# A change to a kernel

A Trainium2 kernel in raw Bass. Each change is traced through the code before it is run; then its result is given, and at the end why.

## The inputs

The reference program's inputs, by name, type and shape:

~~~text
L0_attn_x: float32 [4, 1024, 128]
L0_attn_W_in: float32 [256, 128]
L0_attn_W_state: float32 [128, 128]
L0_attn_W_dt: float32 [128, 128]
L0_attn_b_dt: float32 [128]
L0_attn_A_log: float32 [128]
L0_attn_W_C: float32 [128, 128]
L0_attn_D: float32 [128]
L0_attn_W_out: float32 [128, 128]
L0_ffn_gate_w: float32 [128, 8]
L0_ffn_gate_b: float32 [8]
L0_ffn_w1: float32 [8, 128, 512]
L0_ffn_b1: float32 [8, 512]
L0_ffn_w2: float32 [8, 512, 128]
L0_ffn_b2: float32 [8, 128]
L0_ffn_ln_g: float32 [128]
L0_ffn_ln_b: float32 [128]
L1_attn_xw: float32 [128]
L1_attn_rW: float32 [128, 128]
L1_attn_kW: float32 [128, 128]
L1_attn_vW: float32 [128, 128]
L1_attn_gW: float32 [128, 128]
L1_attn_r_la: float32 [64, 128]
L1_attn_r_lb: float32 [128, 64]
L1_attn_r_ll: float32 [128]
L1_attn_k_la: float32 [64, 128]
L1_attn_k_lb: float32 [128, 64]
L1_attn_k_ll: float32 [128]
L1_attn_v_la: float32 [64, 128]
L1_attn_v_lb: float32 [128, 64]
L1_attn_v_ll: float32 [128]
L1_attn_g_la: float32 [64, 128]
L1_attn_g_lb: float32 [128, 64]
L1_attn_g_ll: float32 [128]
L1_attn_d_la: float32 [64, 128]
L1_attn_d_lb: float32 [128, 64]
L1_attn_d_ll: float32 [128]
L1_attn_ln_w: float32 [8]
L1_attn_ln_b: float32 [8]
L1_attn_oW: float32 [128, 128]
L1_attn_init_state: float32 [16, 8, 8]
L1_attn_u: float32 [128]
L1_ffn_wg: float32 [8, 128]
L1_ffn_w1: float32 [8, 256, 128]
L1_ffn_w3: float32 [8, 256, 128]
L1_ffn_w2: float32 [8, 128, 256]
~~~

## The kernel

This version passes the check below. Parts that the changes do not touch are left out, as marked.

~~~python
from contextlib import ExitStack
import concourse.bass as bass
from concourse import mybir
F32 = mybir.dt.float32
F32R = mybir.dt.float32r
I32 = mybir.dt.int32
AX = mybir.AxisListType
ALU = mybir.AluOpType
ACT = mybir.ActivationFunctionType
P = 128
D = 128
NB, SEQ = 4, 1024
TOK = NB * SEQ
TILE = 512
SUB = TILE // P
NT = TOK // TILE
PAIRS = NT // 2
E = 8
FF = 512
FI = 256
WIDE = FF + FF // P
assert 2 * FI == FF
HEADS, HD = 16, 8
LORA = 64
EPS = 1e-5
TEMP = 0.9
DT_MAX = 10.0
RATE_EPS = 1e-4
# ... lines 29 to 35 stand in the diff
MOST = max(max(groups) for groups in ALL_PARTS)
BODY = 4
UNROLL = 2
RUN = 4
def tiles_of(groups):
    tiles = [(g * P * TOP + E * (P - 1)) // P for g in groups]
    tiles[-1] += -sum(tiles) % BODY
    return tiles
PLACES = P * max(sum(tiles_of(groups)) for groups in ALL_PARTS)
MOST_TILES = max(max(tiles_of(groups)) for groups in ALL_PARTS)
VECTORS = ["L0_attn_b_dt", "L0_attn_A_log", "L0_attn_D", "L1_attn_xw", "L1_attn_r_ll", "L1_attn_k_ll",
           "L1_attn_v_ll", "L1_attn_g_ll", "L1_attn_d_ll", "L1_attn_u"]
COL = {n: i for i, n in enumerate(VECTORS)}
COL_WG = len(VECTORS)
COL_LNW = COL_WG + E
COL_LNB = COL_LNW + 1
COLS = COL_LNB + 1
SQUARES = ["Wu", "Wgate", "Wstate", "Wdt", "WC", "Wout", "rW", "kW", "vW", "gW", "oW"]
LORAS = "rkvgd"
SQ = {n: i for i, n in enumerate(SQUARES)}
SWAPPED = [3, 4, 2]
LA = {"r": (0, 0), "k": (0, 1), "v": (1, 0), "g": (1, 1), "d": (2, 0)}
class Steps:
    def __init__(self, eng, sem, before, held=None):
        self.eng, self.sem, self.before, self.held, self.n = eng, sem, before, held, 0
    def step(self, ins):
        ins.then_inc(self.sem, 1)
        self.n += 1
    def settle(self):
        self.eng.wait_ge(self.sem, self.before + self.n)
    def settle_apart(self):
        self.settle()
        self.eng.sem_inc(self.held, 1)
class Layer:
    def __init__(self, nc, ctx, name):
        self.nc, self.ctx, self.name, self.sems = nc, ctx, name, []
        ctx.callback(self.clear)
    def sb(self, name, shape, dt=F32):
        return self.ctx.enter_context(self.nc.sbuf_tensor(f"{self.name}_{name}", shape, dt))
    def bank(self, name):
        return self.ctx.enter_context(self.nc.psum_tensor(f"{self.name}_{name}", [P, TILE], F32))
    def sem(self, name):
        self.sems.append(self.nc.alloc_semaphore(name=f"{self.name}_{name}"))
        return self.sems[-1]
    def clear(self):
        self.nc.clear_and_free_semaphores(self.sems)
        self.nc.all_engine_barrier()
def row(ap):
    return ap.rearrange("(a n) -> a n", a=1)
# ... lines 85 to 88 left out
def clear(eng, res, slots_x, p, later):
    tiles = tiles_of(PARTS_OF[("gelu",)][0])
# ... lines 91 to 94 left out
def setup(nc, ins, x, res, ident, slots_x, later):
    with ExitStack() as ctx:
# ... lines 97 to 100 left out
        FIRST = PARTS_OF[("gelu",)][0][0]
# ... lines 102 to 128 left out
def first_loads(sp, ins, x, res, slots_x, later):
    tokens = ins["L0_attn_x"].rearrange("b (g p) d -> p (b g) d", p=P)
    first = PARTS_OF[("gelu",)][0][0]
# ... lines 132 to 170 left out
def attention_weights(nc, L, res, ident, block_diag, attention_in):
# ... lines 172 to 202 left out
    def spreads(dve):
# ... lines 204 to 225 left out
    return {"transposes": transposes, "copies": copies, "rates": rates, "spreads": spreads, "negated": negated, "head_matrices": head_matrices}
def mixture(nc, name, kinds, x, res, ident, slots_x, slots_y, spare, begun=None, prefetch=(), block_diag=None, out=None, start=None):
    STAGES = range(len(kinds))
    PARTITIONS = PARTS_OF[kinds]
# ... lines 230 to 233 left out
    PART_GROUPS = [g for groups in PARTITIONS for g in groups]
# ... lines 235 to 240 left out
    CH = {"gelu": FF // P, "swiglu": FI // P}
    WIDTH = {"gelu": WIDE, "swiglu": FF}
    PREFETCH_FROM = 4
    XT = 3
    QUADS = [g // SUB for g in PART_GROUPS]
    QUAD0 = [sum(QUADS[:p]) for p in range(NPARTS + 1)]
# ... lines 247 to 250 left out
    any_gelu, any_swiglu = "gelu" in kinds, "swiglu" in kinds
    gelu = kinds[0] == "gelu"
# ... lines 253 to 260 left out
    gate_of = {"gelu": res["gate0"][:, :], "swiglu": res["cols"][:, COL_WG:COL_WG + E]}
    base_of = {"gelu": res["e_temp"], "swiglu": res["e_one"]}
    with ExitStack() as ctx:
# ... lines 264 to 335 left out
        early = [unused[0:QUADS[0]], unused[QUADS[0]:]] + [[side] * QUADS[p] for p in ALL[EARLY:]]
# ... lines 337 to 355 left out
        came = [[[L.sem(f"came{p}_{q}_{k}") for k in range(TOP)] for q in range(QUADS[p])] for p in ALL]
# ... lines 357 to 364 left out
        later_weights = attention_weights(nc, L, res, ident, block_diag, begun["attention_in"]) if begun else None
# ... lines 366 to 368 left out
        def run(eng, body, beside, breaks=(), prepare=lambda i, needed: None):
            i = 0
            while i < ITERS:
                n = i
                alone = [0, ITERS - 1, *ITER0[1:-1]]
                while n not in alone and n not in beside and (n == i or n not in breaks):
# ... lines 375 to 386 left out
                else:
                    body(i, i == 0, i == ITERS - 1, beside.get(i, {}), (prepare(i, "gelu" in (now, was)), 0, i % 2), now, was)
                    i += 1
        @block.sync
        def _(sp):
            table_of = {"gelu": res.get("w1"), "swiglu": res["s13"]}
            used_of = {"gelu": hid_ready, "swiglu": h_ready}
# ... lines 394 to 455 left out
        def _(pe):
            def turn_tokens(p, q):
# ... lines 458 to 466 left out
            def logits(p, q):
# ... lines 468 to 489 left out
                pe.wait_ge(hid_ready, s + 1)
                for c in range(FF // P):
                    last = pe.matmul(hb[j][:, c * P:(c + 1) * P], weights[:, j, c * P:(c + 1) * P], xsT[j // SET][:, j % SET, :],
                                     start=True, stop=True)
                last.then_inc(h_ready, 1)
            def second_products(s, j, e, kind):
                pe.wait_ge(hid_ready, s + (1 + BANKS))
                if j % SET == 0:
                    pe.wait_ge(y_done, s + SET)
                r, o = j % RING, ob[j // SET % 2][:, j % SET * D:(j % SET + 1) * D]
                w2 = res["w2" if kind == "gelu" else "s2"][:, :, :].rearrange("p (e c) d -> p e c d", e=E)
                for c in range(CH[kind]):
                    last = pe.matmul(o, hid[:, r, c * P:(c + 1) * P], w2[:, bass.ds(e, 1), c, :].rearrange("p a d -> p (a d)"),
                                     start=c == 0, stop=c == CH[kind] - 1)
                last.then_inc(out_ready, 1)
            def word_of(i, _needed):
                return pe.value_load(words[0:1, bass.ds(i, 1)], min_val=0, max_val=E ** DIGITS - 1)
            def body(i, first, last, beside, ready, now, was):
                word, u, odd = ready
                expert_of = lambda d: pe.snap((word >> (3 * (u * BODY + d))) & (E - 1), min_val=0, max_val=E - 1)
                for j in range(BODY):
                    s = i * BODY + j
                    if j == 0:
                        turn_set(i * 2 + 1, 1, i, odd)
                    first_products(s, j, i)
                    if not (first and j < LAG):
                        second_products(s - LAG, (j - LAG) % BODY, expert_of(j), now if j >= LAG else was)
                    if j == 2 and not last:
                        turn_set(i * 2 + 2, 0, i + 1, 1 - odd)
                    for part in beside.get(j, []):
                        part()
                if first:
                    pe.wait_ge(table_ready, 2)
                if last:
                    for d in range(LAG):
                        second_products(NTILES - LAG + d, BODY - LAG + d, expert_of(BODY + d), now)
            pe.sem_inc(xt_used, XT)
            pe.sem_inc(h_ready, 2 * SET)
            pe.sem_inc(out_ready, RING)
            for p in range(EARLY):
                for q in range(QUADS[p]):
                    turn_tokens(p, q)
                    if q:
                        logits(p, q - 1)
                logits(p, QUADS[p] - 1)
                count_tokens(p)
            pe.wait_ge(table_ready, 1)
            if weights_in:
                pe.wait_ge(weights_in, 48)
# ... lines 539 to 545 stand in the diff
                      ("swiglu",): {1: {2: at(turn_tokens, 2, 0), 3: at(turn_tokens, 2, 1)},
                                    2: {2: at(logits, 2, 0) + at(logits, 2, 1)},
                                    3: {2: at(count_tokens, 2)},
                                    9: {0: at(turn_tokens, 3, 0), 2: at(logits, 3, 0)},
                                    10: {2: at(count_tokens, 3)}},
                      ("gelu", "swiglu"): {0: {2: at(turn_tokens, 2, 0), 3: at(turn_tokens, 2, 1)},
                                           1: {2: at(logits, 2, 0) + at(logits, 2, 1)},
                                           2: {2: at(count_tokens, 2)},
                                           6: {0: at(turn_tokens, 3, 0), 1: at(turn_tokens, 3, 1), 3: at(logits, 3, 0) + at(logits, 3, 1)},
                                           7: {2: at(count_tokens, 3)},
                                           17: {0: at(turn_tokens, 4, 0), 1: at(turn_tokens, 4, 1), 2: at(logits, 4, 0) + at(logits, 4, 1)},
                                           18: {1: at(count_tokens, 4)},
                                           21: {1: at(turn_tokens, 5, 0), 2: at(turn_tokens, 5, 1), 3: at(turn_tokens, 5, 2)},
                                           22: {0: at(logits, 5, 0) + at(logits, 5, 1) + at(logits, 5, 2), 3: at(count_tokens, 5)},
                                           32: {0: at(turn_tokens, 6, 0), 1: at(turn_tokens, 6, 1), 2: at(logits, 6, 0) + at(logits, 6, 1)},
                                           33: {1: at(count_tokens, 6)},
                                           34: {1: at(turn_tokens, 7, 0), 2: at(logits, 7, 0)},
                                           35: {1: at(count_tokens, 7)}}}[kinds]
            run(pe, body, beside,
                {upto(p): (lambda p=p: pe.wait_ge(table_ready, p + 1)) for p in range(1, NPARTS)}, word_of)
            if later_weights:
                pe.wait_ge(hid_ready, NTILES + BANKS)
                pe.wait_ge(set_ready, NTILES // SET + 1)
                later_weights["transposes"](pe, unused)
        @block.scalar
        def _(act):
            def copy_set(k, half):
                act.wait_ge(turned, k + 1)
                act.wait_ge(h_ready, k * SET + SET)
                act.copy(xsT[half][:, :, :], turn[:, 0:SET * P].rearrange("p (j d) -> p j d", j=SET)).then_inc(set_ready, 1)
            def nonlinear(s, j, kind):
                act.wait_ge(h_ready, s + 1 + 2 * SET)
                if kind == "gelu":
                    act.wait_ge(out_ready, s + 1)
                    for c in range(CH[kind]):
                        last = act.activation(hid[:, j % RING, c * P:(c + 1) * P], hb[j][:, c * P:(c + 1) * P], ACT.Gelu,
                                              bias=weights[:, j, FF + c:FF + c + 1])
                    last.then_inc(hid_ready, 1)
                else:
                    act.activation(sil[:, j, :], hb[j][:, 0:FI], ACT.Silu).then_inc(sil_ready, 1)
            def store(k, odd, stage):
                act.wait_ge(y_done, k * SET + 3 * SET)
                at = k - ITER0[stage] * (BODY // SET)
                act.dma_start(slots_y[bass.ds(at * (SET * P), SET * P), :].rearrange("(j p) d -> p j d", p=P), ys[odd][:, :, :])\
                   .then_inc(stored[odd], 16)
            def scale_lower(p, q):
                act.wait_ge(gates_ready, p + 1)
                act.wait_ge(came[p][q][0], 16 * SUB)
                for g in range(q * SUB, (q + 1) * SUB):
                    last = act.activation(back[p][0][:, g, :], back[p][0][:, g, :], ACT.Copy, scale=own[p][:, 0, g:g + 1])
                last.then_inc(lower_scaled, 1)
            def copy_tokens(p, q):
                n = QUAD0[p] + q
                act.wait_ge(xt_ps, n + 1)
                act.wait_ge(xt_used, n + 1)
                act.copy(xT[:, n % XT, :], early[p][q][:, :]).then_inc(xt_copied, 1)
            def body(i, first, last, beside, _ready, now, was):
                for j in range(BODY):
                    s = i * BODY + j
                    if j == 0:
                        copy_set(i * 2 + 1, 1)
                    nonlinear(s, j, now)
                    if j == 2 and not last:
                        copy_set(i * 2 + 2, 0)
                    if (j - LAG) % SET == 0:
                        k = (j - LAG) // SET - 1
                        if not (first and k < 0):
                            store(i * 2 + k, k % 2, kinds.index(was))
                    for part in beside.get(j, []):
                        part()
            act.sem_inc(set_ready, 1)
            if gelu:
                act.sem_inc(hid_ready, BANKS)
            for p in range(EARLY):
                for q in range(QUADS[p]):
                    copy_tokens(p, q)
            nc.scalar.preload_act_table(ACT.Gelu if gelu else ACT.Silu)
# ... lines 623 to 634 stand in the diff
                                    13: {0: at(scale_lower, 0, 0), 1: at(scale_lower, 0, 1)},
                                    18: {3: at(scale_lower, 1, 0)},
                                    19: {1: at(scale_lower, 1, 1), 3: at(scale_lower, 1, 2)}},
                      ("gelu", "swiglu"): {0: {2: at(copy_tokens, 2, 0), 3: at(copy_tokens, 2, 1)},
                                           6: {0: at(copy_tokens, 3, 0), 1: at(copy_tokens, 3, 1)},
                                           12: {1: at(scale_lower, 0, 0)},
                                           15: {0: at(scale_lower, 1, 0)},
                                           16: {3: at(scale_lower, 1, 1)},
                                           17: {0: at(copy_tokens, 4, 0), 1: at(copy_tokens, 4, 1)},
                                           18: {2: at(scale_lower, 1, 2)},
                                           19: {1: at(scale_lower, 2, 0)},
                                           21: {1: at(copy_tokens, 5, 0), 2: at(copy_tokens, 5, 1), 3: at(copy_tokens, 5, 2)},
                                           23: {2: at(scale_lower, 2, 1)},
                                           28: {3: at(scale_lower, 3, 0)},
                                           30: {0: at(scale_lower, 3, 1)},
                                           32: {0: at(copy_tokens, 6, 0), 1: at(copy_tokens, 6, 1)},
                                           33: {0: at(scale_lower, 4, 0)},
                                           34: {1: at(copy_tokens, 7, 0), 2: at(scale_lower, 4, 1)},
                                           40: {1: at(scale_lower, 5, 0)},
                                           41: {3: at(scale_lower, 5, 1)},
                                           43: {1: at(scale_lower, 5, 2)}}}[kinds]
            small = ATTENTION_LOADS
            for n, load in enumerate(prefetch):
                i, j = divmod(n, BODY) if n < small else (-(-small // BODY) + (n - small) // 2, (n - small) % 2 * 2)
                beside.setdefault(PREFETCH_FROM + i, {}).setdefault(j, []).append(lambda load=load: load(act))
# ... lines 660 to 666 stand in the diff
                scale_lower(p, q)
            if later_weights:
                later_weights["rates"](act)
        @block.vector
        def _(dve):
            ch = Steps(dve, chain, 0, held)
            def stats(p):
                if p == 1 and tokens_in:
                    dve.wait_ge(tokens_in, 16)
                if STAGE[p]:
                    dve.wait_ge(combined, (GROUP0[p] + PART_GROUPS[p]) // SUB)
                for g in range(PART_GROUPS[p]):
                    last = dve.bn_stats(st[:, COL0[p] + g, :], x[:, GROUP0[p] + g, :])
                ch.step(last)
                ch.settle()
                for g in range(COL0[p], COL0[p] + PART_GROUPS[p]):
                    last = dve.bn_aggr(mv[:, g, :], st[:, g, :])
                ch.step(last)
                ch.settle()
                dve.tensor_scalar(group(ve, p), mv[:, COL0[p]:COL0[p] + PART_GROUPS[p], 1], EPS, None, ALU.add).then_inc(var_ready, 1)
            def normalise(p):
                dve.wait_ge(rstd_ready, p + 1)
                for q in range(QUADS[p]):
                    for g in range(q * SUB, (q + 1) * SUB):
                        col = COL0[p] + g
                        last = dve.tensor_scalar(tokens[p][:, g, :], x[:, GROUP0[p] + g, :], mv[:, col, 0:1], rstd[:, col:col + 1], ALU.subtract, ALU.mult)
                    last.then_inc(xn_ready, 1)
            def route(p):
                dve.wait_ge(xt_used, QUAD0[p + 1] + XT)
                lg_ps = counts[p][:, 0:CW[p]].rearrange("p (g e) -> p g e", e=E)
                if KIND[p] == "gelu":
                    ch.step(dve.tensor_tensor(lg[p][:, :, :], lg_ps, res["gate_bias"][:, :].rearrange("p (a e) -> p a e", a=1)
                                              .broadcast_to([P, PART_GROUPS[p], E]), ALU.add))
                else:
                    ch.step(dve.tensor_copy(lg[p][:, :, :], lg_ps))
                ch.settle()
                for g in range(PART_GROUPS[p]):
                    last = dve.max(top[p][:, g, :], lg[p][:, g, :])
                ch.step(last)
                ch.settle()
                dve.tensor_tensor(diff[p][:, :], top[p][:, :, 1], top[p][:, :, 0], ALU.subtract).then_inc(diff_ready, 1)
                ch.step(dve.tensor_copy(res["replace"][:, GROUP0[p]:GROUP0[p] + PART_GROUPS[p], 0:TOP], top[p][:, :, 0:TOP]))
                ch.settle()
                for g in range(PART_GROUPS[p]):
                    last = dve.match_replace(cut[p][:, g, :], res["replace"][:, GROUP0[p] + g, :], lg[p][:, g, :], -BIG)
                ch.step(last)
                ch.settle()
                dve.tensor_tensor(mask[p][:, :, :], cut[p][:, :, :], lg[p][:, :, :], ALU.not_equal).then_inc(mask_ready, 1)
# ... lines 715 to 794 left out
            def multiply(s, j):
                dve.wait_ge(sil_ready, s + (1 - TILE0[kinds.index("swiglu") * PARTS]))
# ... lines 797 to 812 left out
            def body(i, first, last, beside, ready, now, was):
                experts, u, _odd = ready
                for j in range(BODY):
                    s = i * BODY + j
                    if now == "swiglu":
# ... lines 818 to 821 left out
                    for part in beside.get(j, []):
# ... lines 823 to 828 left out
            def combine(p, q):
                gs = range(q * SUB, (q + 1) * SUB)
                y = back[p]
                dve.wait_ge(came[p][q][1], 16 * SUB)
                dve.wait_ge(lower_scaled, QUAD0[p] + q + 1)
                for g in gs:
                    last = dve.scalar_tensor_tensor(y[0][:, g, :], y[1][:, g, :], own[p][:, 1, g:g + 1], y[0][:, g, :], ALU.mult, ALU.add)
                ch.step(last)
                ch.settle()
                wide = slice(q * SUB, (q + 1) * SUB)
                if KIND[p] == "swiglu":
                    xt = x[:, GROUP0[p] + q * SUB:GROUP0[p] + (q + 1) * SUB, :]
                    dve.scalar_tensor_tensor(xt, y[0][:, wide, :], 0.5, xt, ALU.mult, ALU.add).then_inc(combined, 1)
            def norm(p, q):
                if KIND[p] == "swiglu":
                    return
                gs = range(q * SUB, (q + 1) * SUB)
                wide = slice(q * SUB, (q + 1) * SUB)
                y = back[p]
                for g in gs:
                    last = dve.bn_stats(st2[p][:, g, :], y[0][:, g, :])
                ch.step(last)
                ch.settle()
                for g in gs:
                    last = dve.bn_aggr(mv2[p][:, g, :], st2[p][:, g, :])
                ch.step(last)
                ch.settle()
                dve.tensor_scalar(ve2[p][:, wide], mv2[p][:, wide, 1], EPS, None, ALU.add).then_inc(var2, 1)
                for g in gs:
                    last = dve.scalar_tensor_tensor(y[1][:, g, :], y[0][:, g, :], mv2[p][:, g, 0:1], res["post_g"][:, :], ALU.subtract, ALU.mult)
                ch.step(last)
            def finish(p, q):
                if KIND[p] == "swiglu":
                    return
                gs = range(q * SUB, (q + 1) * SUB)
                y = back[p]
                dve.wait_ge(rstd2_ready, QUAD0[p] + q + 1)
                ch.settle()
                dve.wait_ge(shifted, QUAD0[p] + q + 1)
                for g in gs:
                    xg = x[:, GROUP0[p] + g, :]
                    last = dve.scalar_tensor_tensor(xg, y[1][:, g, :], rstd2[p][:, g:g + 1], xg, ALU.mult, ALU.add)
                last.then_inc(combined, 1)
            dve.sem_inc(y_done, 2 * SET)
            for k in range(2):
                dve.sem_inc(stored[k], 16)
            if not gelu:
                dve.sem_inc(hid_ready, BANKS)
            dve.memset(expert[:, :], 0.0)
            stats(0)
            normalise(0)
            stats(1)
            route(0)
            places(0)
            normalise(1)
            table(0)
            stats(2)
            route(1)
            places(1)
            table(1)
            if gelu:
                normalise(2)
                stats(3)
            at = lambda f, *a: [lambda: f(*a)]
            beside = {("gelu",): {2: {0: at(route, 2)},
                                  3: {0: at(places, 2), 2: at(table, 2)},
                                  5: {0: at(normalise, 3), 2: at(gates, 0)},
                                  7: {0: at(route, 3)},
                                  8: {0: at(places, 3), 2: at(table, 3)},
# ... lines 898 to 908 stand in the diff
                                    4: {0: at(places, 2), 2: at(table, 2)},
                                    5: {2: at(gates, 0)},
                                    6: {0: at(stats, 3)},
                                    7: {0: at(gates, 1)},
                                    8: {0: at(normalise, 3)},
                                    10: {0: at(route, 3)},
                                    11: {0: at(places, 3), 2: at(table, 3)},
                                    12: {0: at(gates, 2)},
                                    13: {1: at(combine, 0, 0), 2: at(combine, 0, 1)},
                                    15: {0: at(gates, 3)},
                                    19: {0: at(combine, 1, 0), 2: at(combine, 1, 1)},
                                    20: {0: at(combine, 1, 2)}},
                      ("gelu", "swiglu"): {2: {0: at(route, 2)},
                                           3: {0: at(places, 2), 2: at(table, 2)},
                                           5: {0: at(normalise, 3), 2: at(gates, 0)},
                                           7: {0: at(route, 3)},
                                           8: {0: at(places, 3), 2: at(table, 3)},
                                           9: {0: at(gates, 1)},
                                           11: {0: at(gates, 2)},
                                           12: {2: at(combine, 0, 0), 3: at(norm, 0, 0)},
                                           13: {0: at(gates, 3)},
                                           14: {1: at(finish, 0, 0)},
                                           15: {1: at(combine, 1, 0) + at(norm, 1, 0), 3: at(finish, 1, 0)},
                                           16: {0: at(stats, 4), 3: at(normalise, 4)},
                                           17: {0: at(combine, 1, 1) + at(norm, 1, 1), 3: at(route, 4)},
                                           18: {0: at(finish, 1, 1), 1: at(places, 4), 3: at(combine, 1, 2) + at(norm, 1, 2)},
                                           19: {0: at(table, 4), 2: at(combine, 2, 0) + at(norm, 2, 0)},
                                           20: {1: at(finish, 1, 2), 2: at(finish, 2, 0), 3: at(stats, 5)},
                                           21: {0: at(normalise, 5)},
                                           22: {1: at(route, 5)},
                                           23: {0: at(places, 5), 2: at(table, 5), 3: at(combine, 2, 1) + at(norm, 2, 1)},
                                           24: {1: at(gates, 4)},
                                           25: {2: at(finish, 2, 1)},
                                           28: {2: at(gates, 5)},
                                           29: {0: at(combine, 3, 0) + at(norm, 3, 0)},
                                           30: {1: at(combine, 3, 1) + at(norm, 3, 1), 3: at(finish, 3, 0)},
                                           31: {0: at(stats, 6), 1: at(finish, 3, 1), 3: at(normalise, 6)},
                                           32: {1: at(stats, 7), 3: at(route, 6)},
                                           33: {1: at(normalise, 7), 2: at(places, 6), 3: at(combine, 4, 0)},
                                           34: {0: at(table, 6), 2: at(combine, 4, 1), 3: at(route, 7)},
                                           35: {2: at(places, 7)},
                                           36: {0: at(table, 7)},
                                           37: {3: at(gates, 6)},
                                           38: {2: at(gates, 7)},
                                           40: {2: at(combine, 5, 0)},
                                           42: {0: at(combine, 5, 1)},
                                           43: {2: at(combine, 5, 2)}}}[kinds]
            if gelu:
                dve.wait_ge(table_ready, 1)
                if bias_in:
                    dve.wait_ge(bias_in, 16)
                dve.sem_inc(held, 1)
            if later_weights:
                beside[20] = {1: at(later_weights["spreads"], dve)}
            with_words = [p for p in range(1, min(NPARTS, PARTS + 1))] if gelu else []
            run(dve, body, beside, {upto(p): (lambda p=p: await_table(p)) for p in with_words}, experts_of)
            if both:
                for p, q in ((6, 0), (6, 1), (7, 0)):
                    combine(p, q)
# ... lines 968 to 980 stand in the diff
            else:
                for p, q in ((2, 0), (2, 1), (3, 0)):
                    combine(p, q)
        @block.gpsimd
        def _(pool):
            def power(p):
                pool.wait_ge(var_ready, p + 1)
                pool.tensor_tensor(group(rstd, p), group(ve, p), res["neg_half"][:, 0:PART_GROUPS[p]], ALU.pow).then_inc(rstd_ready, 1)
            def gate_power(p):
                pool.wait_ge(diff_ready, p + 1)
                pool.tensor_tensor(e2[p][:, :], base_of[KIND[p]][:, 0:PART_GROUPS[p]], diff[p][:, :], ALU.pow).then_inc(e2_ready, 1)
            rests, shifts = Steps(pool, rested, 0), Steps(pool, shifted, 0)
            def shift():
                xt = x[:, shifts.n * SUB:(shifts.n + 1) * SUB, :]
                shifts.step(pool.tensor_tensor(xt, xt, res["post_b"][:, :].rearrange("p (a d) -> p a d", a=1).broadcast_to([P, SUB, D]), ALU.add))
                shifts.settle()
            def rest(shifting=False):
                if gelu and shifting and shifts.n < GROUPS // SUB:
                    shift()
                    return
                rests.step(pool.tensor_tensor(pause[:, :], res["ones"][:, 0:SUB], res["neg_half"][:, 0:SUB], ALU.add))
                rests.settle()
            def send(p, groups=None):
                pool.wait_ge(index_ready, p + 1)
                if begun:
                    pool.wait_ge(begun[f"slots_zeroed{p}"], 16)
                for g in groups or range(PART_GROUPS[p]):
                    for k in range(TOP):
                        n = g * TOP + k
                        if p and n and n % RUN == 0:
                            rest(shifting=p == PARTS - 1)
                        pool.indirect_dma_start(slots_x[:, :], bass.IndirectOffsetOnAxis(index[p][:, k, g:g + 1], 0),
                                                tokens[p][:, g, :], None).then_inc(sent[p], 16)
            def fetch(p, q, beside_products=True, choices=range(TOP)):
                for k in choices:
                    for g in range(q * SUB, (q + 1) * SUB):
                        if beside_products and g % RUN == 0:
                            rest(shifting=p == 1)
                        pool.indirect_dma_start(back[p][k][:, g, :], None, slots_y[0:(SLOT0[p] + PART_TILES[p]) * P, :],
                                                bass.IndirectOffsetOnAxis(index[p][:, k, g:g + 1], 0)).then_inc(came[p][q][k], 16)
            def final_power(p, q):
                if KIND[p] == "gelu":
                    pool.wait_ge(var2, QUAD0[p] + q + 1)
                    wide = slice(q * SUB, (q + 1) * SUB)
                    pool.tensor_tensor(rstd2[p][:, wide], ve2[p][:, wide], res["neg_half"][:, wide], ALU.pow).then_inc(rstd2_ready, 1)
            def await_sets(sets):
                pool.wait_ge(stored[0], (sets + 1) // 2 * 16 + 16)
                pool.wait_ge(stored[1], sets // 2 * 16 + 16)
# ... lines 1029 to 1042 left out
            for q in range(QUADS[0]):
                fetch(0, q)
# ... lines 1045 to 1049 left out
            if both:
                final_power(0, 0)
                fetch(1, 0)
                fetch(1, 1, choices=[0])
                final_power(1, 0)
                fetch(1, 1, choices=[1])
                power(4)
                fetch(1, 2, choices=[0])
                final_power(1, 1)
                fetch(1, 2, choices=[1])
                for p in range(PARTS):
                    pool.wait_ge(sent[p], SENT[p])
                await_sets(-(-TILE0[3] // SET))
                fetch(2, 0)
                send(4, range(0, 4))
                final_power(1, 2)
                final_power(2, 0)
                send(4, range(4, 6))
                power(5)
                send(4, range(6, 8))
                gate_power(4)
                fetch(2, 1)
                send(5, range(0, 4))
                final_power(2, 1)
                send(5, range(4, 12))
                gate_power(5)
                await_sets(TILE0[4] // SET)
                fetch(3, 0)
                fetch(3, 1)
                final_power(3, 0)
                final_power(3, 1)
                power(6)
                for p in (4, 5):
                    pool.wait_ge(sent[p], SENT[p])
                await_sets(-(-TILE0[5] // SET))
                fetch(4, 0)
                power(7)
                fetch(4, 1)
                send(6)
                gate_power(6)
                send(7)
                gate_power(7)
                await_sets(-(-TILE0[6] // SET))
                for q in range(QUADS[5]):
                    fetch(5, q)
                for p in (6, 7):
                    pool.wait_ge(sent[p], SENT[p])
                await_sets(-(-TILE0[7] // SET))
                fetch(6, 0)
                fetch(6, 1, beside_products=False)
# ... lines 1100 to 1123 stand in the diff
    PAIRS = [range(b, b + 2) for b in range(0, NB, 2)]
    col = lambda n: res["cols"][:, COL[n]:COL[n] + 1]
    w = lambda n: res["sqT"][:, SQ[n], :]
    with ExitStack() as ctx:
        L = Layer(nc, ctx, "ssm")
        per_batch = lambda n, shape=(P, TILE): [L.sb(f"{n}{b}", list(shape)) for b in range(NB)]
        xn = per_batch("xn", (P, SUB, D))
        xT, u, sg, ab, dt, nbt = (per_batch(n) for n in ("xT", "u", "sg", "ab", "dt", "nbt"))
        shift = per_batch("shift", (P, SUB))
        h = ab
        carry = per_batch("carry", (P, 1))
        per_step = lambda n, *shape: [per_batch(f"{n}{k}_", (P, *shape)) for k in range(STEPS_OF_TIME)]
        st, mv, ve, rstd = per_step("st", SUB, 6), per_step("mv", SUB, 2), per_step("ve", SUB), per_step("rstd", SUB)
        bank_a = [L.bank(f"bank_a{b}") for b in range(NB)]
        bank_b = [L.bank(f"bank_b{b}") for b in range(NB)]
        names = ("var_ready", "rstd_ready", "xn_ready", "xt_ps", "xt_ready", "ug_ready", "u_ready", "tanh_done", "sg_done",
                 "dt_ready", "bt_ready", "abs_done", "exp_done", "ln_done", "max_done", "dt_done", "decay_done",
                 "scan_done", "y_ready", "gated", "z_ready", "out_ready", "added", "chain")
        (var_ready, rstd_ready, xn_ready, xt_ps, xt_ready, ug_ready, u_ready, tanh_done, sg_done, dt_ready, bt_ready,
         abs_done, exp_done, ln_done, max_done, dt_done, decay_done, scan_done, y_ready, gated, z_ready, out_ready,
         added, chain) = (L.sem(n) for n in names)
        shift_ready = L.sem("shift_ready")
        weights_turned, weights_copied = L.sem("weights_turned"), L.sem("weights_copied")
        weights = []
        for half, raw in enumerate(("raw_s1", "raw_s3")):
            for k in range(0, E * FI // P, 4):
                e = slice(k * P // FI, (k + 4) * P // FI)
                weights.append(([res[raw][:, k + j, :] for j in range(4)], res["s13"][:, e, half * FI:(half + 1) * FI]))
        for k in range(0, E * FI // P, 4):
            weights.append(([res["raw_s2"][:, (k + j) // 2, ((k + j) % 2) * P:((k + j) % 2 + 1) * P] for j in range(4)],
                            res["s2"][:, k:k + 4, :]))
        banks = bank_a + bank_b
        block = ctx.enter_context(nc.Block())
        @block.tensor
        def _(pe):
            pe.wait_ge(swiglu_in, 16 * 3 * QUARTERS)
            for n, (srcs, _dst) in enumerate(weights):
                if n >= len(banks):
                    pe.wait_ge(weights_copied, n - len(banks) + 1)
                for j, src in enumerate(srcs):
                    last = pe.transpose(banks[n % len(banks)][:, j * P:(j + 1) * P], src, ident[:, :])
                last.then_inc(weights_turned, 1)
            pe.wait_ge(weights_copied, len(weights))
            with pe.Fori(0, STEPS_OF_TIME) as k:
                c = k * NB
                for b in range(NB):
                    pe.wait_ge(xn_ready, c + b + 1)
                    for s in range(SUB):
                        last = pe.transpose(bank_a[b][:, s * P:(s + 1) * P], xn[b][:, s, :], ident[:, :])
# ... lines 1173 to 1616 left out
def build(nc, ins, out, layers=6):
    with ExitStack() as ctx:
# ... lines 1619 to 1636 left out
        with ExitStack() as raw:
# ... lines 1638 to 1643 left out
            with ExitStack() as first:
# ... lines 1645 to 1657 left out
                if layers > 2:
                    mixture(nc, "gelu1", ("gelu", "swiglu"), x, res, ident, slots_x, slots_y, idle)
            if layers > 4:
                receptance(nc, x, res, ident, block_diag)
            if layers > 5:
                mixture(nc, "swiglu1", ("swiglu",), x, res, ident, slots_x, slots_y, idle, out=out)
# ... lines 1664 to 1690 left out
~~~

## The check

Each version is built for the chip and then run in the instruction-level simulator with its race detector on. The run must end, and the outputs must be finite and agree with the reference within bounds. A version can fail by a data race, a semaphore race, a deadlock, NaN or inf, wrong values, a read of memory that it has not written, or a refusal by the build. The simulator fills memory that was never written with NaN and refuses most reads of bytes that still belong to an earlier tile.

## Change 1, to the kernel above

~~~diff
--- before.py
+++ after.py
@@ -29,7 +29,7 @@
 BIG = 3.0e38
 TOP = 2
 GROUPS = TOK // P
-PARTS_OF = {("gelu",): ((4, 12, 12, 4),), ("swiglu",): ((8, 12, 8, 4),), ("gelu", "swiglu"): ((4, 12, 8, 8), (8, 12, 8, 4))}
+PARTS_OF = {("gelu",): ((8, 12, 8, 4),), ("swiglu",): ((8, 12, 8, 4),), ("gelu", "swiglu"): ((4, 12, 8, 8), (8, 12, 8, 4))}
 PARTS = 4
 EARLY = 2
 ALL_PARTS = [groups for stages in PARTS_OF.values() for groups in stages]
@@ -539,7 +539,7 @@
             turn_set(0, 0, 0, 0)
             at = lambda f, *a: [lambda: f(*a)]
             beside = {("gelu",): {0: {2: at(turn_tokens, 2, 0), 3: at(turn_tokens, 2, 1)},
-                                  1: {0: at(turn_tokens, 2, 2), 2: at(logits, 2, 0) + at(logits, 2, 1) + at(logits, 2, 2)},
+                                  1: {2: at(logits, 2, 0) + at(logits, 2, 1)},
                                   2: {2: at(count_tokens, 2)},
                                   6: {0: at(turn_tokens, 3, 0), 2: at(logits, 3, 0)},
                                   7: {2: at(count_tokens, 3)}},
@@ -623,12 +623,12 @@
             copy_set(0, 0)
             at = lambda f, *a: [lambda: f(*a)]
             beside = {("gelu",): {0: {2: at(copy_tokens, 2, 0), 3: at(copy_tokens, 2, 1)},
-                                  1: {0: at(copy_tokens, 2, 2)},
                                   6: {0: at(copy_tokens, 3, 0)},
                                   12: {1: at(scale_lower, 0, 0)},
-                                  16: {1: at(scale_lower, 1, 0)},
-                                  17: {1: at(scale_lower, 1, 1)},
-                                  18: {1: at(scale_lower, 1, 2)},
+                                  13: {1: at(scale_lower, 0, 1)},
+                                  17: {1: at(scale_lower, 1, 0)},
+                                  18: {1: at(scale_lower, 1, 1)},
+                                  20: {1: at(scale_lower, 1, 2)},
                                   22: {1: at(scale_lower, 2, 0)}},
                       ("swiglu",): {1: {2: at(copy_tokens, 2, 0), 3: at(copy_tokens, 2, 1)},
                                     9: {0: at(copy_tokens, 3, 0)},
@@ -660,7 +660,7 @@
             run(act, body, beside)
             for k in range(NTILES // SET - LAG, NTILES // SET):
                 store(k, k % 2, len(kinds) - 1)
-            for p, q in {("gelu",): ((2, 1), (2, 2), (3, 0)), ("swiglu",): ((2, 0), (2, 1), (3, 0)),
+            for p, q in {("gelu",): ((2, 1), (3, 0)), ("swiglu",): ((2, 0), (2, 1), (3, 0)),
                          ("gelu", "swiglu"): ((6, 0), (6, 1), (7, 0))}[kinds]:
                 if later_weights and p == 3:
                     later_weights["copies"](act, unused)
@@ -898,11 +898,13 @@
                                   9: {0: at(gates, 1)},
                                   11: {0: at(gates, 2)},
                                   12: {2: at(combine, 0, 0), 3: at(norm, 0, 0)},
+                                  13: {2: at(combine, 0, 1), 3: at(norm, 0, 1)},
                                   14: {0: at(gates, 3)},
-                                  16: {0: at(finish, 0, 0), 2: at(combine, 1, 0), 3: at(norm, 1, 0)},
-                                  17: {0: at(finish, 1, 0), 2: at(combine, 1, 1), 3: at(norm, 1, 1)},
-                                  18: {0: at(finish, 1, 1), 2: at(combine, 1, 2), 3: at(norm, 1, 2)},
-                                  19: {0: at(finish, 1, 2)},
+                                  16: {0: at(finish, 0, 0), 2: at(finish, 0, 1)},
+                                  17: {2: at(combine, 1, 0), 3: at(norm, 1, 0)},
+                                  18: {2: at(combine, 1, 1), 3: at(norm, 1, 1)},
+                                  20: {2: at(combine, 1, 2), 3: at(norm, 1, 2)},
+                                  21: {0: at(finish, 1, 0), 2: at(finish, 1, 1)},
                                   22: {2: at(combine, 2, 0), 3: at(norm, 2, 0)}},
                       ("swiglu",): {1: {0: at(normalise, 2)},
                                     3: {0: at(route, 2)},
@@ -968,13 +970,11 @@
             elif gelu:
                 combine(2, 1)
                 norm(2, 1)
-                combine(2, 2)
-                norm(2, 2)
+                finish(1, 2)
                 finish(2, 0)
                 combine(3, 0)
                 norm(3, 0)
                 finish(2, 1)
-                finish(2, 2)
                 if later_weights:
                     later_weights["negated"](dve)
                 finish(3, 0)
@@ -1100,24 +1100,25 @@
                 await_sets(NTILES // SET)
                 fetch(7, 0, beside_products=False)
                 return
+            for q in range(QUADS[0]):
+                final_power(0, q)
             for q in range(QUADS[1]):
                 fetch(1, q)
-            for p in range(2):
-                for q in range(QUADS[p]):
-                    final_power(p, q)
             if later_weights:
                 later_weights["head_matrices"](pool)
             for p in range(PARTS):
                 pool.wait_ge(sent[p], SENT[p])
             await_sets(-(-TILE0[3] // SET))
-            for q in range(QUADS[2]):
-                fetch(2, q, beside_products=q < QUADS[2] - 1)
+            final_power(1, 0)
+            final_power(1, 1)
+            fetch(2, 0)
+            final_power(1, 2)
+            fetch(2, 1, beside_products=False)
             final_power(2, 0)
             pool.wait_ge(combined, QUAD0[1])
             await_sets(NTILES // SET)
             fetch(3, 0, beside_products=False)
-            for q in range(1, QUADS[2]):
-                final_power(2, q)
+            final_power(2, 1)
             final_power(3, 0)
 def state_space(nc, x, res, ident, swiglu_in):
     STEPS_OF_TIME = SEQ // TILE
~~~

### Trace

1. The diff, hunk by hunk.
 - `PARTS_OF[("gelu",)]` goes from (4,12,12,4) to (8,12,8,4). This changes QUADS, QUAD0, GROUP0, TILE0 and the sizes of `tokens`, `back`, `ve2` and `early`.
 - PE `beside`: turn and logits of (2,2) go.
 - ACT `beside`: `copy_tokens(2,2)` goes, `scale_lower(0,1)` comes in at 13, and the (1,q) calls move to 17, 18 and 20. The ACT tail drops (2,2).
 - DVE `beside`: `combine`/`norm(0,1)` at 13, `finish(0,*)` at 16, (1,0) at 17, (1,1) at 18, (1,2) at 20, `finish(1,0)` and `finish(1,1)` at 21.
 - DVE tail: (2,2) goes and `finish(1,2)` arrives.
 - Pool: the order of `final_power` and `fetch` changes (semaphores `var2`, `rstd2_ready`, `came`, `combined`).

2. Numbers. `tiles_of`: 8 groups give (2048+1016)//128 = 23, 12 give 31, 4 give 15. The new tiles are 23,31,23,15 = 92, and the old 15,31,31,15 = 92. So there are 23 iterations, 0 to 22, as before. TILE0 = 0,23,54,77. QUADS = 2,3,2,1 and QUAD0 = 0,2,5,7,8. MOST stays 12, MOST_TILES 31 and PLACES 92·128. The `came` semaphores stay at 8·2.

3. Do the early banks suffice? `unused[0:2]` and `unused[2:]` must hold 2+3 banks. The list is in lines left out, so this stays open; the same goes for the aliasing of `back`. No verdict is drawn from it.

4. Token turning. PE turns (2,0) and (2,1), which are n = 5 and 6, in slots 2 and 0 of XT = 3. ACT copies in the same order. `route(2)` waits for `xt_used` at QUAD0[3]+3 = 10. The initial 3 plus logits of n = 0..6 give 10, from PE iteration 1, before DVE iteration 2 needs it. Part 3 gives n = 7. Closed.

5. `lower_scaled`. ACT issues (0,0) at 12, (0,1) at 13, (1,0) at 17, (1,1) at 18, (1,2) at 20 and (2,0) at 22, then (2,1) and (3,0). That makes 8 in quad order, matching `dve.wait_ge(lower_scaled, QUAD0[p] + q + 1)`. Closed.

6. Can `finish(1,0)` at 21 lock with Pool? It needs `rstd2_ready` 3. Pool first passes `await_sets(39)`: `stored[0]` 20·16+16 and `stored[1]` 19·16+16. The tail `range(NTILES // SET - LAG, NTILES // SET)` fits LAG = 2, so ACT issues store 38 in body 20 at j = 0. It waits for `y_done` 82, that is tiles 0..77 after the initial 4. DVE at iteration 21 stands at s = 84. The exact lag of the evacuation is left out, but a lag near LAG leaves room. ACT's `scale_lower(1,2)` at 20 comes after that store, and `fetch(1,2)` precedes the await. No cycle is visible.

7. Shifts. `finish(0,1)` needs `shifted` 2: one from `send(3)` at n = 4, the other at the latest from the first rest of `fetch(1,0)`, which follows `final_power(0,1)` (`var2` 2, `norm(0,1)` at 13). `fetch(1,*)` gives six in all, so seven are visible for the eight that `finish(3,0)` needs. Parts 1 and 3 keep 12 and 4 groups, so these counts do not move, and the passing version must draw the eighth from a line left out. Closed.

8. Does every `norm` in the dictionary run? The new entry is `20: {2: at(combine, 1, 2), 3: at(norm, 1, 2)}`. After the dictionary comes:
 `if later_weights: beside[20] = {1: at(later_weights["spreads"], dve)}`
 This assigns the whole of iteration 20 and does not merge. The old gelu table had entries at 19 and 22 and none at 20, so nothing was lost then. Now `combine(1,2)` and `norm(1,2)` vanish wherever `later_weights` is set.

9. Is it set? `later_weights = attention_weights(...) if begun else None`. The printed "gelu1" call uses ("gelu","swiglu") and passes no `begun`. The ("gelu",) call lies in lines left out. The parameter, `slots_zeroed{p}`, `begun["attention_in"]` and the L0 loads all belong to layer 0, and the `later_weights` lines inside `elif gelu` serve that kind. So the first mixture very probably has it. Neither dropped call appears in the DVE tail, which holds only `finish(1,2)`.

10. Follow `var2`. The norms that run are (0,0), (0,1), (1,0), (1,1) = 4 by iteration 18. Pool passes `final_power(1,0)` at 3 and `final_power(1,1)` at 4, then issues `fetch(2,0)`. It waits for 5 in `final_power(1,2)`. DVE reaches iteration 22, and `norm(2,0)` makes `var2` 5. Pool then reads `ve2[1][:, 8:12]`, which the missing `norm(1,2)` alone writes: stale or NaN bytes, depending on whether that address was used earlier.

11. Pool issues `fetch(2,1)` and waits for `var2` 6 in `final_power(2,0)`. The DVE tail runs `combine(2,1)` and `norm(2,1)`: 6. `finish(1,2)` passes with `rstd2_ready` 5 and reads `back[1][1]` of quad 2. Its `came[1][2][1]` was to be waited on only by the dropped `combine`. The Trainium skill's DMA page says only the full completion semaphore means landed data. `finish(2,0)` passes with 6.

12. The end. Pool sees `combined` ≥ 2, awaits 46 sets and issues `fetch(3,0)`. DVE runs `combine(3,0)` and `norm(3,0)`: `var2` = 7. Pool passes `final_power(2,1)` at 7, then `final_power(3,0)` waits for QUAD0[3]+0+1 = 8. Only seven increments exist. DVE passes `finish(2,1)` (`rstd2_ready` 7), then `finish(3,0)` waits for 8, which only Pool could give. Both stand for ever.

13. The remaining places. `pool.wait_ge(combined, QUAD0[1])` is now 2, meaning both `finish(0,*)`, in DVE order before any other increment. `fetch(2)` covers tiles below 77, within 39 sets. `neg_half[:, wide]` stays within 12 columns. These close.

14. Weighing. The overwritten `beside[20]` drops one `norm`, so `var2` ends at 7 against a wait for 8. This stall comes on every schedule unless something stops the run sooner. On the way lie the read of unwritten `ve2` and the read of the fetched rows without a wait on `came[1][2][1]`. The former may surface as NaN, depending on earlier use of the bytes, and the latter as a race. The forecast is a deadlock at the end of the first mixture, with NaN or a race as the alternatives.

Verdict before the run: it deadlocks (chance of passing: 4 in 100).

### Result

The version read memory that it had not written, or went out of bounds.

~~~text
RuntimeError: Attempt to read data for sbuf tensor gelu0_ve21 (id: 150) accessed memory that's uninitialized
~~~

## Trying a fix

Steps 8 to 10 found it. `gelu0_ve21` is, by its name, `ve2[1]` of the first mixture; its columns 8 to 11 lack `norm(1,2)`, lost to `beside[20] = {...}`. The repair must add `spreads` to iteration 20 and keep `combine(1,2)` and `norm(1,2)` there.

~~~diff
--- before.py
+++ after.py
@@ -962,5 +962,5 @@
                 dve.sem_inc(held, 1)
             if later_weights:
-                beside[20] = {1: at(later_weights["spreads"], dve)}
+                beside.setdefault(20, {}).setdefault(1, []).extend(at(later_weights["spreads"], dve))
             with_words = [p for p in range(1, min(NPARTS, PARTS + 1))] if gelu else []
             run(dve, body, beside, {upto(p): (lambda p=p: await_table(p)) for p in with_words}, experts_of)
~~~

Iteration 20 now runs `spreads` at 1, `combine(1,2)` at 2 and `norm(1,2)` at 3, so `ve2[1]` is written before `var2` reaches 5, the fetched rows are waited for, and `var2` ends at 8. New risks are a buffer shared between `spreads` and the late part 1 work, and the left-out bank and `back` aliasing under the new part sizes. A second fault there is possible, but a pass is more likely. Chance of passing: 80 in 100.

The patched version passed the check.

The run confirms that keeping both calls in entry 20 is enough for the check; the patched version was not run on a chip. The call of the first mixture stands in lines left out, so step 9 could only infer that `later_weights` is set there; the pass bears this out, because the patched line runs only when it is set. The patch cures the fault and gives up no part of the change. "The repair must add `spreads` to iteration 20" is too strong: the printed gelu table has no entry at 19, so assigning `spreads` there would also overwrite nothing.

## Why change 1 failed

The rule is that of plain dictionary assignment, and it comes from the code: `beside[20] = ...` replaces the whole entry. Before the change the gelu table had no entry 20, so the line took nothing away.

A count such as `var2` does not say which `norm` raised it, so a later part's norm let Pool's read through.

A chip would be harmed too (not run): it would take whatever bytes are there, then Pool would wait for `var2` 8 with seven increments.

The trace in hindsight. Steps 8 to 10 reached the cause and the very read. Step 14 ranked it wrongly: "The former may surface as NaN, depending on earlier use of the bytes", with the stall of step 12 put first. Steps 10 and 11 place `final_power(1,2)` before `fetch(2,1)`, well before the last wait, and the check is stated to refuse a read of memory not written. The assumption was that such a read could pass on silently. The read should have been ranked above the hang.

The count of step 7 holds, but only by inference: it has the eighth shift drawn from "a line left out". Printed code gives only seven: `send(3)` at n = 4, and six rests in `fetch(1, q)`, two for each of three quads. The patched version has the same parts and passes, so its `finish(3, 0)` does get the eighth; the point has no bearing on this result.

To carry over. When calls are moved into or added to an entry of a schedule dictionary, check every later assignment to the same key. When the only writer of some bytes is lost and the check refuses a read of unwritten memory, rank a read that a counting semaphore still lets through above a wait that comes after it and falls short.
